# A change to a kernel

A Trainium2 kernel in Tile. Each change is traced through the code before it is run; then its result is given, and at the end why.

## The inputs

From the reference program:

~~~python
kernel_name = 'mk_seq_postln_d1_jaxref_r2_f7d420'
~~~

The reference program's inputs, by name, type and shape:

~~~text
L0_attn_x: float32 [16, 1024, 512]
L0_attn_Wqkv: float32 [1536, 512]
L0_attn_bqkv: float32 [1536]
L0_attn_gq: float32 [512]
L0_attn_gk: float32 [512]
L0_attn_Wout: float32 [512, 512]
L0_attn_bout: float32 [512]
L0_attn_gout: float32 [512]
L0_ffn_W_r: float32 [512, 512]
L0_ffn_W_k: float32 [512, 512]
L0_ffn_W_v: float32 [512, 512]
L0_ffn_mu_r: float32 [512]
L0_ffn_mu_k: float32 [512]
~~~

## The kernel

This version passes the check below.

~~~python
from contextlib import ExitStack
import concourse.bass as bass
import concourse.tile as tile
from concourse import mybir
from concourse.masks import make_identity
from concourse._compat import with_exitstack
F32 = mybir.dt.float32
F32R = mybir.dt.float32r
BF16 = mybir.dt.bfloat16
AF = mybir.ActivationFunctionType
ALU = mybir.AluOpType
AX = mybir.AxisListType
P = 128
DIM = 512
NC_ = DIM // P
HEADS = 16
DH = 32
HH = DH // 2
VW = 2 * P + 2
HT = 512
NT = HT // P
RMS_EPS = 1.1920929e-07
EPS_LIN = 1e-06
LN_EPS = 1e-05
@with_exitstack
def kernel_body(
    ctx: ExitStack,
    tc: tile.TileContext,
    x: bass.AP,
    xt: bass.AP,
    wqkv: bass.AP,
    bqkv: bass.AP,
    gqk: bass.AP,
    wout: bass.AP,
    bout: bass.AP,
    gout: bass.AP,
    wr: bass.AP,
    wk: bass.AP,
    wv: bass.AP,
    mu_r: bass.AP,
    mu_k: bass.AP,
    cos_t: bass.AP,
    sin_t: bass.AP,
    out: bass.AP,
):
    nc = tc.nc
    V, S, G, T = nc.vector, nc.scalar, nc.gpsimd, nc.tensor
    N = x.shape[0]
    NB = N // 8
    NH = N // NT
    const = ctx.enter_context(tc.tile_pool(name="const", bufs=1))
    dram = ctx.enter_context(tc.tile_pool(name="dram", bufs=1, space=bass.MemoryType.DRAM))
    def f32(ap):
        return ap.bitcast(F32)
    q_d, m_d, ks_d = {}, {}, {}
    ident = const.tile([P, P], F32, name="ident")
    make_identity(nc, ident)
    rstd_all = const.tile([P, N, 2], F32, name="rstd_all")
    mhalf = const.tile([P, 2], F32, name="mhalf")
    V.memset(mhalf, -0.5)
    def rsqrt(dst, src):
        G.tensor_tensor(dst, src, mhalf[:, 0 : src.shape[1]], ALU.pow)
    w_f = {}
    for n in "krv":
        for h in "hl":
            w_f[n, h] = const.tile([P, NC_, DIM], F32R, name=f"w_{n}{h}")
    with ExitStack() as a_ctx:
        ca = a_ctx.enter_context(tc.tile_pool(name="consta", bufs=1))
        wa = a_ctx.enter_context(tc.tile_pool(name="worka", bufs=1))
        pa = a_ctx.enter_context(tc.tile_pool(name="psuma", bufs=1, space=bass.MemoryType.PSUM))
        xts, xh, xl = {}, {}, {}
        def load_xt(i):
            xts[i] = wa.tile([P, NC_, P], F32, tag="xt", bufs=2, name=f"xt{i}")
            nc.sync.dma_start(out=xts[i], in_=xt[i])
        def split_x(i):
            xh[i] = wa.tile([P, NC_, P], F32R, tag="xh", bufs=3, name=f"xh{i}")
            xl[i] = wa.tile([P, NC_, P], F32R, tag="xl", bufs=3, name=f"xl{i}")
            S.copy(xh[i], xts[i])
            V.tensor_sub(xl[i], xts[i], f32(xh[i]))
            xts.pop(i)
        load_xt(0)
        w_qkv = {h: ca.tile([P, NC_, 3 * DIM], F32R, name=f"wqkv_{h}") for h in "hl"}
        w_o = {h: ca.tile([P, NC_, DIM], F32R, name=f"wout_{h}") for h in "hl"}
        def split_w(dst, src, c, cols, lo, dma):
            w = wa.tile([P, DIM], F32, tag="wstage", bufs=2, name="wstage")
            dma.dma_start(out=w, in_=src[:, c, cols])
            S.copy(dst["h"][:, c, cols], w)
            lo.tensor_sub(dst["l"][:, c, cols], w, f32(dst["h"][:, c, cols]))
        split_x(0)
        for c in range(NC_):
            split_w(w_qkv, wqkv, c, slice(0, DIM), V, nc.sync)
            split_w(w_qkv, wqkv, c, slice(DIM, 2 * DIM), G, nc.scalar)
        for c in range(NC_):
            split_w(w_qkv, wqkv, c, slice(2 * DIM, 3 * DIM), (V, G)[c % 2], nc.scalar)
        load_xt(1)
        split_x(1)
        load_xt(2)
        b_qk = ca.tile([P, 2 * DIM], F32, name="b_qk")
        nc.scalar.dma_start(out=b_qk, in_=bqkv[0 : 2 * DIM].partition_broadcast(P))
        g_qk = ca.tile([P, 2 * DIM], F32, name="g_qk")
        nc.scalar.dma_start(out=g_qk, in_=gqk.partition_broadcast(P))
        cos = ca.tile([P, 8, HH], F32, name="cos")
        nc.scalar.dma_start(out=cos, in_=cos_t)
        sin = ca.tile([P, 8, HH], F32, name="sin")
        nc.scalar.dma_start(out=sin, in_=sin_t)
        bvm = ca.tile([P, NC_, P], F32, name="bvm")
        nc.scalar.dma_start(
            out=bvm.rearrange("p g n -> p (g n)"),
            in_=bqkv[2 * DIM : 3 * DIM].partition_broadcast(P),
        )
        mask = ca.tile([P, P], F32, name="mask")
        V.memset(mask, 0.0)
        for h in range(P // DH):
            V.memset(mask[h * DH : (h + 1) * DH, h * DH : (h + 1) * DH], 1.0)
        for g in range(NC_):
            V.tensor_mul(bvm[:, g, :], bvm[:, g, :], mask)
        state = {}
        ps_kv = {}
        def bank_a(name):
            return pa.tile([P, DIM], F32, tag="mm", bufs=4, name=name)
        def proj(i, j):
            ps = bank_a(f"ps{'qkv'[j]}{i}")
            cols = slice(j * DIM, (j + 1) * DIM)
            for c in range(NC_):
                for n, (a, b) in enumerate(((xh, "h"), (xh, "l"), (xl, "h"))):
                    T.matmul(
                        ps,
                        lhsT=a[i][:, c, :],
                        rhs=w_qkv[b][:, c, cols],
                        start=(c == 0 and n == 0),
                        stop=(c == NC_ - 1 and n == 2),
                    )
            return ps
        def norm_rope(i, ps):
            qk = wa.tile([P, 2 * DIM], F32, tag="qk", bufs=2, name=f"qk{i}")
            ss = wa.tile([P, 2], F32, tag="ss", bufs=3, name=f"ss{i}")
            junk = wa.tile([P, DIM], BF16, tag="junk", name=f"junk{i}")
            for j in range(2):
                cols = slice(j * DIM, (j + 1) * DIM)
                V.tensor_add(qk[:, cols], ps[j], b_qk[:, cols])
                S.activation(junk, qk[:, cols], AF.Square, accum_out=ss[:, j : j + 1])
            V.tensor_scalar(ss, ss, 1.0 / DIM, RMS_EPS, ALU.mult, ALU.add)
            rsqrt(rstd_all[:, i, :], ss)
            G.tensor_mul(qk, qk, g_qk)
            t1 = wa.tile([P, 2 * DIM], F32, tag="t1", bufs=1, name=f"t1{i}")
            t2 = wa.tile([P, 2 * DIM], F32, tag="t2", bufs=1, name=f"t2{i}")
            ro = wa.tile([P, 2 * DIM], F32, tag="ro", bufs=2, name=f"ro{i}")
            def rows(tl):
                return tl.rearrange("p (h i) -> p h i", i=HH)
            def halves(tl):
                return tl.rearrange("p (h two i) -> p h two i", two=2, i=HH)
            def table(tb):
                return tb[:, i % 8, :].unsqueeze(1).to_broadcast([P, 4 * HEADS, HH])
            V.tensor_mul(rows(t1), rows(qk), table(cos))
            V.tensor_mul(rows(t2), rows(qk), table(sin))
            a1, a2, o = halves(t1), halves(t2), halves(ro)
            V.tensor_sub(o[:, :, 0, :], a1[:, :, 0, :], a2[:, :, 1, :])
            V.tensor_add(o[:, :, 1, :], a2[:, :, 0, :], a1[:, :, 1, :])
            q_d[i] = dram.tile([P, DIM], F32, name=f"q_d{i}")
            nc.sync.dma_start(out=q_d[i], in_=ro[:, 0:DIM])
            kh = wa.tile([P, DIM], F32R, tag="kh", bufs=3, name=f"kh{i}")
            kl = wa.tile([P, DIM], F32R, tag="kl", bufs=3, name=f"kl{i}")
            S.activation(kh, ro[:, DIM : 2 * DIM], AF.Relu)
            V.scalar_tensor_tensor(
                kl, ro[:, DIM : 2 * DIM], 0.0, f32(kh), ALU.max, ALU.subtract
            )
            return kh, kl
        def scale_v(i, ps):
            v = wa.tile([P, NC_, VW], F32R, tag="v", bufs=3, name=f"v{i}")
            rs = rstd_all[:, i, 1:2]
            pv = ps.rearrange("p (g n) -> p g n", g=NC_)
            vh, vl = v[:, :, 0:P], v[:, :, P + 2 : VW]
            S.activation(vh, pv, AF.Copy, scale=rs)
            V.scalar_tensor_tensor(vl, pv, rs, f32(vh), ALU.mult, ALU.subtract)
            rb = rs.unsqueeze(1).to_broadcast([P, NC_, 1])
            V.tensor_copy(v[:, :, P : P + 1], rb)
            V.tensor_sub(v[:, :, P + 1 : P + 2], rb, f32(v[:, :, P : P + 1]))
            return v
        def add_kv(i):
            kh, kl, v = state.pop(i)
            b, t = i // 8, i % 8
            if t == 0:
                ps_kv[b] = pa.tile([P, NC_, DIM], F32, tag="kv", bufs=1, name=f"pskv{b}")
            for g in range(NC_):
                cols = slice(g * P, (g + 1) * P)
                T.matmul(
                    ps_kv[b][:, g, 0:VW],
                    lhsT=kh[:, cols],
                    rhs=v[:, g, :],
                    start=(t == 0),
                    stop=False,
                    skip_group_check=True,
                )
                T.matmul(
                    ps_kv[b][:, g, 0 : P + 2],
                    lhsT=kl[:, cols],
                    rhs=v[:, g, 0 : P + 2],
                    start=False,
                    stop=(t == 7),
                    skip_group_check=True,
                )
        fin = {}
        def finish_a(b):
            ps = ps_kv.pop(b)
            kc = wa.tile([P, NC_], F32, tag="kc", name=f"kc{b}")
            V.reduce_sum(kc, ps[:, :, P : P + 2], AX.X)
            kv = wa.tile([P, NC_, P], F32, tag="kv", name=f"kv{b}")
            S.copy(kv, ps[:, :, P + 2 : VW])
            V.tensor_add(kv, kv, ps[:, :, 0:P])
            V.tensor_mul(kv, kv, mask.unsqueeze(1).to_broadcast([P, NC_, P]))
            ks_d[b] = dram.tile([NC_, P], F32, name=f"ks_d{b}")
            with nc.allow_non_contiguous_dma(reason="512 numbers"):
                nc.sync.dma_start(out=ks_d[b].rearrange("g p -> p g"), in_=kc)
            for g in range(NC_):
                V.scalar_tensor_tensor(
                    kv[:, g, :], bvm[:, g, :], kc[:, g : g + 1], kv[:, g, :], ALU.mult, ALU.add
                )
            fin[b] = kv
        def finish_b(b):
            kv = fin.pop(b)
            ps_t = bank_a(f"pskvt{b}").rearrange("p (g n) -> p g n", g=NC_)
            for g in range(NC_):
                T.transpose(ps_t[:, g, :], kv[:, g, :], ident)
            th = wa.tile([P, NC_, P], F32R, tag="kvth", name=f"kvth{b}")
            tl = wa.tile([P, NC_, P], F32R, tag="kvtl", name=f"kvtl{b}")
            S.copy(th, ps_t)
            V.tensor_sub(tl, ps_t, f32(th))
            fin[b] = th, tl
        def finish_c(b, g):
            th, tl = fin[b]
            if g == 0:
                m_d[b] = dram.tile([P, 2, NC_, DIM], F32, name=f"m_d{b}")
            ps = bank_a(f"psm{b}{g}")
            for n, (a, r) in enumerate(((th, "h"), (th, "l"), (tl, "h"))):
                T.matmul(ps, lhsT=a[:, g, :], rhs=w_o[r][:, g, :], start=(n == 0), stop=(n == 2))
            m = wa.tile([P, 2, DIM], F32R, tag="m", bufs=1, name=f"m{b}{g}")
            S.copy(m[:, 0, :], ps)
            V.tensor_sub(m[:, 1, :], ps, f32(m[:, 0, :]))
            nc.sync.dma_start(out=m_d[b][:, :, g, :], in_=f32(m))
        late = [(w_o, wout, c) for c in range(NC_)]
        for n, w in (("k", wk), ("r", wr), ("v", wv)):
            late += [({h: w_f[n, h] for h in "hl"}, w, c) for c in range(NC_)]
        for i in range(N + 4):
            if i + 3 < N:
                load_xt(i + 3)
            if i + 2 < N:
                split_x(i + 2)
            if i < N:
                ps = [proj(i, 0), proj(i, 1)]
            b, t = divmod(i - 2, 8)
            if 0 <= i - 2 < N:
                add_kv(i - 2)
                if t == 7:
                    finish_a(b)
            if 0 <= i - 3 and t == 0 and b > 0 or i == N + 2:
                finish_b((i - 3) // 8)
            if i < N:
                pv = proj(i, 2)
            for g in range(NC_):
                if i - 2 >= 8 and b > 0 and t == 1 + g and i < N:
                    finish_c(b - 1, g)
            if i == N + 2:
                for g in range(NC_):
                    finish_c(NB - 1, g)
            if i < N:
                kh, kl = norm_rope(i, ps)
                v = scale_v(i, pv)
                state[i] = kh, kl, v
            if 1 <= i and late and i < N:
                d, w, c = late.pop(0)
                split_w(d, w, c, slice(0, DIM), G, nc.sync)
    cb = ctx.enter_context(tc.tile_pool(name="constb", reuse_waits="tile", bufs=1))
    wb = ctx.enter_context(tc.tile_pool(name="workb", reuse_waits="tile", bufs=1))
    pb = ctx.enter_context(tc.tile_pool(name="psumb", reuse_waits="tile", bufs=1, space=bass.MemoryType.PSUM))
    b_out = cb.tile([P, DIM], F32, name="b_out")
    nc.scalar.dma_start(out=b_out, in_=bout.partition_broadcast(P))
    g_out = cb.tile([P, DIM], F32, name="g_out")
    nc.scalar.dma_start(out=g_out, in_=gout.partition_broadcast(P))
    mu, omm = {}, {}
    for n, m in (("k", mu_k), ("r", mu_r)):
        mu[n] = cb.tile([P, NC_], F32, name=f"mu_{n}")
        nc.scalar.dma_start(out=mu[n], in_=m)
        omm[n] = cb.tile([P, NC_], F32, name=f"omm_{n}")
        V.tensor_scalar(omm[n], mu[n], -1.0, 1.0, ALU.mult, ALU.add)
    halo = cb.tile([P, NC_], F32, name="halo")
    xs, qs, qT, ms, ksb = {}, {}, {}, {}, {}
    def bank(name):
        return pb.tile([P, DIM], F32, tag="mm", bufs=5, name=name)
    def small(w, tag, name):
        return wb.tile([P, w], F32, tag=tag, bufs=4, name=name)
    def load_m(b, c):
        ms[b, c] = wb.tile([P, 2, DIM], F32R, tag="m", bufs=6, name=f"mb{b}{c}")
        nc.sync.dma_start(out=f32(ms[b, c]), in_=m_d[b][:, :, c, :])
        if c == 0:
            ksb[b] = wb.tile([P, DIM], F32, tag="ks", bufs=2, name=f"ksb{b}")
            nc.sync.dma_start(
                out=ksb[b], in_=ks_d[b].rearrange("g p -> (g p)").partition_broadcast(P)
            )
    def load_q(j):
        qs[j] = wb.tile([P, DIM], F32, tag="q", bufs=3, name=f"q{j}")
        nc.sync.dma_start(out=qs[j], in_=q_d[j])
    def load_x(j):
        xs[j] = wb.tile([P, DIM], F32, tag="x", bufs=11, name=f"x{j}")
        nc.sync.dma_start(out=xs[j], in_=x[j])
    def heads(tl):
        return tl.rearrange("p (h d) -> p h d", d=DH)
    def part_q(j):
        q = qs[j]
        pr = wb.tile([P, DIM], F32, tag="y", bufs=2, name=f"pr{j}")
        V.scalar_tensor_tensor(pr, q, 0.0, ksb[j // 8], ALU.max, ALU.mult)
        den = small(HEADS, "den", f"den{j}")
        V.reduce_sum(den, heads(pr), AX.X)
        rs = rstd_all[:, j, 0:1]
        V.tensor_scalar(den, den, rs, EPS_LIN, ALU.mult, ALU.add)
        V.reciprocal(den, den)
        V.tensor_scalar(den, den, rs, None, ALU.mult)
        V.scalar_tensor_tensor(
            heads(q), heads(q), 0.0, den.unsqueeze(2).to_broadcast([P, HEADS, DH]), ALU.max, ALU.mult
        )
    def part_qt(j):
        q = qs.pop(j)
        ps = pb.tile([P, NC_, P], F32, tag="qt", bufs=1, name=f"psqt{j}")
        for c in range(NC_):
            T.transpose(ps[:, c, :], q[:, c * P : (c + 1) * P], ident)
        th = wb.tile([P, NC_, P], F32R, tag="qth", bufs=2, name=f"qth{j}")
        tl = wb.tile([P, NC_, P], F32R, tag="qtl", bufs=2, name=f"qtl{j}")
        S.copy(th, ps)
        V.tensor_sub(tl, ps, f32(th))
        qT[j] = th, tl
    def product(ps, pairs, rows, cols):
        n = len(pairs)
        for c, (a, b) in enumerate(pairs):
            for k, (u, w) in enumerate(((0, 0), (0, 1), (1, 0))):
                T.matmul(
                    ps,
                    lhsT=a[u][:, rows],
                    rhs=b[w][:, cols],
                    start=(c == 0 and k == 0),
                    stop=(c == n - 1 and k == 2),
                )
    every = slice(0, DIM)
    def part_m(j):
        th, tl = qT.pop(j)
        ps = bank(f"psy{j}")
        m = [ms[j // 8, c] for c in range(NC_)]
        product(
            ps,
            [((th[:, c, :], tl[:, c, :]), (m[c][:, 0, :], m[c][:, 1, :])) for c in range(NC_)],
            slice(0, P),
            every,
        )
        return ps
    def layernorm(xt, sm, name):
        nm = small(1, "nm", f"nm{name}")
        V.tensor_scalar(nm, sm, -1.0 / DIM, None, ALU.mult)
        sq = small(1, "sq", f"sq{name}")
        junk = wb.tile([P, DIM], BF16, tag="junk", name=f"junk{name}")
        S.activation(junk, xt, AF.Square, bias=nm, accum_out=sq)
        V.tensor_scalar(sq, sq, 1.0 / DIM, LN_EPS, ALU.mult, ALU.add)
        rs = small(1, "rs", f"rs{name}")
        rsqrt(rs, sq)
        V.tensor_mul(nm, nm, rs)
        S.activation(xt, xt, AF.Identity, scale=rs, bias=nm)
    def part_y(j, ps):
        y = wb.tile([P, DIM], F32, tag="y", bufs=2, name=f"y{j}")
        V.tensor_add(y, ps, b_out)
        ss = small(1, "sq", f"yss{j}")
        junk = wb.tile([P, DIM], BF16, tag="junk", name=f"yjunk{j}")
        S.activation(junk, y, AF.Square, accum_out=ss)
        V.tensor_scalar(ss, ss, 1.0 / DIM, RMS_EPS, ALU.mult, ALU.add)
        rs = small(1, "rs", f"yrs{j}")
        rsqrt(rs, ss)
        G.tensor_mul(y, y, g_out)
        sm = small(1, "sm", f"ysm{j}")
        V.scalar_tensor_tensor(xs[j], y, rs, xs[j], ALU.mult, ALU.add, accum_out=sm)
        layernorm(xs[j], sm, f"a{j}")
    mix = {}
    def part_t(s, c):
        ps = pb.tile([P, HT], F32, tag="t", bufs=2, name=f"pst{s}{c}")
        for t in range(NT):
            T.transpose(
                ps[:, t * P : (t + 1) * P], xs[NT * s + t][:, c * P : (c + 1) * P], ident
            )
        for n in "kr":
            m = wb.tile([P, HT], F32, tag="mix", bufs=3, name=f"mix{n}{s}{c}")
            S.activation(m, ps, AF.Copy, scale=mu[n][:, c : c + 1])
            V.scalar_tensor_tensor(
                m[:, 1:HT], ps[:, 0 : HT - 1], omm[n][:, c : c + 1], m[:, 1:HT], ALU.mult, ALU.add
            )
            if s % 2 == 1:
                V.scalar_tensor_tensor(
                    m[:, 0:1], halo[:, c : c + 1], omm[n][:, c : c + 1], m[:, 0:1], ALU.mult, ALU.add
                )
            bufs = {"k": 5, "r": 6}[n]
            mh = wb.tile([P, HT], F32R, tag=f"m{n}h", bufs=bufs, name=f"m{n}h{s}{c}")
            ml = wb.tile([P, HT], F32R, tag=f"m{n}l", bufs=bufs, name=f"m{n}l{s}{c}")
            S.copy(mh, m)
            G.tensor_sub(ml, m, f32(mh))
            mix[s, n, c] = mh, ml
        if s % 2 == 0:
            V.tensor_copy(halo[:, c : c + 1], ps[:, HT - 1 : HT])
    kact, gate = {}, {}
    def w_pair(n, c):
        return w_f[n, "h"][:, c, :], w_f[n, "l"][:, c, :]
    def part_fk(s, o):
        ps = bank(f"psk{s}{o}")
        product(
            ps,
            [(w_pair("k", c), mix[s, "k", c]) for c in range(NC_)],
            slice(o * P, (o + 1) * P),
            every,
        )
        r = wb.tile([P, HT], F32, tag="r", bufs=2, name=f"r{s}{o}")
        S.activation(r, ps, AF.Relu)
        kh = wb.tile([P, HT], F32R, tag="kah", bufs=5, name=f"kah{s}{o}")
        kl = wb.tile([P, HT], F32R, tag="kal", bufs=5, name=f"kal{s}{o}")
        S.activation(kh, r, AF.Square)
        S.activation(r, r, AF.Square)
        G.tensor_sub(kl, r, f32(kh))
        kact[s, o] = kh, kl
    def part_fr(s, t):
        ps = bank(f"psr{s}{t}")
        product(
            ps,
            [(mix[s, "r", c], w_pair("r", c)) for c in range(NC_)],
            slice(t * P, (t + 1) * P),
            every,
        )
        gate[s, t] = wb.tile([P, DIM], F32, tag="gate", bufs=4, name=f"gate{s}{t}")
        S.activation(gate[s, t], ps, AF.Sigmoid)
    def part_fv(s, t):
        j = NT * s + t
        ps = bank(f"psv{s}{t}")
        product(
            ps,
            [(kact[s, o], w_pair("v", o)) for o in range(NC_)],
            slice(t * P, (t + 1) * P),
            every,
        )
        z = gate.pop((s, t))
        V.tensor_mul(z, z, ps)
        sm = small(1, "sm", f"zsm{j}")
        V.scalar_tensor_tensor(xs[j], z, 1.0, xs[j], ALU.mult, ALU.add, accum_out=sm)
        layernorm(xs[j], sm, f"f{j}")
        nc.sync.dma_start(out=out[j], in_=xs[j])
    ffn = (
        (("k", 0), ("k", 1), ("k", 2)),
        (("k", 3), ("t", 0), ("r", 0), ("r", 1)),
        (("t", 1), ("r", 2), ("r", 3), ("t", 2), ("v", 0)),
        (("t", 3), ("v", 1), ("v", 2), ("v", 3)),
    )
    for c in range(NC_):
        load_m(0, c)
    load_q(0)
    load_q(1)
    load_x(0)
    for s in range(-2, NH):
        for u in range(NT):
            j = NT * (s + 2) + u
            if j + 2 < N:
                load_q(j + 2)
            if j + 1 < N:
                load_x(j + 1)
            if j == 0:
                part_q(0)
                part_qt(0)
            if j + 1 < N:
                part_q(j + 1)
            for what, n in ffn[u]:
                if what == "t":
                    if 0 <= s + 1 < NH:
                        part_t(s + 1, n)
                elif s >= 0:
                    {"k": part_fk, "r": part_fr, "v": part_fv}[what](s, n)
            if j < N:
                ps = part_m(j)
                if j + 1 < N:
                    part_qt(j + 1)
                part_y(j, ps)
                if j % 8 in (6, 7) and j // 8 + 1 < NB:
                    for c in (0, 1) if j % 8 == 6 else (2, 3):
                        load_m(j // 8 + 1, c)
def kernel(
    L0_attn_x,
    L0_attn_Wqkv,
    L0_attn_bqkv,
    L0_attn_gq,
    L0_attn_gk,
    L0_attn_Wout,
    L0_attn_bout,
    L0_attn_gout,
    L0_ffn_W_r,
    L0_ffn_W_k,
    L0_ffn_W_v,
    L0_ffn_mu_r,
    L0_ffn_mu_k,
):
    import numpy as np
    import concourse.bacc as bacc
    from concourse.bass_utils import run_bass_kernel_spmd
    x = np.asarray(L0_attn_x)
    length = x.shape[1]
    inv_freq = (
        np.float32(1.0)
        / np.power(np.float64(10000.0), np.arange(0, DH, 2) / DH).astype(np.float32)
    ).astype(np.float32)
    freqs = np.outer(np.arange(length, dtype=np.float32), inv_freq).astype(np.float32)
    freqs = freqs.reshape(length // P, P, HH).transpose(1, 0, 2)
    perm = np.arange(DIM).reshape(HEADS, HH, 2).transpose(0, 2, 1).reshape(DIM)
    qkv = np.concatenate([perm, DIM + perm, 2 * DIM + np.arange(DIM)])
    def chunks(w):
        return np.asarray(w).T.reshape(NC_, P, -1).transpose(1, 0, 2)
    xt = x.reshape(-1, P, NC_, P).transpose(0, 3, 2, 1)
    given = {
        "x": x.reshape(-1, P, DIM),
        "xt": xt,
        "wqkv": chunks(np.asarray(L0_attn_Wqkv)[qkv]),
        "bqkv": np.asarray(L0_attn_bqkv)[qkv],
        "gqk": np.concatenate([np.asarray(L0_attn_gq)[perm], np.asarray(L0_attn_gk)[perm]]),
        "wout": chunks(L0_attn_Wout),
        "bout": L0_attn_bout,
        "gout": L0_attn_gout,
        "wr": chunks(L0_ffn_W_r),
        "wk": chunks(L0_ffn_W_k),
        "wv": chunks(L0_ffn_W_v),
        "mu_r": np.asarray(L0_ffn_mu_r).reshape(NC_, P).T,
        "mu_k": np.asarray(L0_ffn_mu_k).reshape(NC_, P).T,
        "cos_t": np.cos(freqs.astype(np.float64)).astype(np.float32),
        "sin_t": np.sin(freqs.astype(np.float64)).astype(np.float32),
    }
    nc = bacc.Bacc("TRN2", target_bir_lowering=False, num_devices=1)
    arrays, args = {}, []
    for name, a in given.items():
        a = np.ascontiguousarray(a)
        arrays[f"in_{name}_dram"] = a
        args.append(
            nc.dram_tensor(
                f"in_{name}_dram", a.shape, mybir.dt.from_np(a.dtype), kind="ExternalInput"
            ).ap()
        )
    args.append(
        nc.dram_tensor("out_0_dram", given["x"].shape, F32, kind="ExternalOutput").ap()
    )
    with tile.TileContext(nc) as tc:
        kernel_body(tc, *args)
    r = run_bass_kernel_spmd(nc, [arrays], core_ids=[0])
    return r.results[0]["out_0_dram"].reshape(x.shape)
~~~

## The check

Each version is built for the chip and then run in the instruction-level simulator with its race detector on. The run must end, and the outputs must be finite and agree with the reference within bounds. A version can fail by a data race, a semaphore race, a deadlock, NaN or inf, wrong values, a read of memory that it has not written, or a refusal by the build. The simulator fills memory that was never written with NaN and refuses most reads of bytes that still belong to an earlier tile. Tile gives a tile its slot at its first write; tiles of one tag take their slots in the order in which the code first writes them, while other ready work may be reordered; a deadlock over slots is found when the kernel is built.

## Change 1, to the kernel above

~~~diff
--- before.py
+++ after.py
@@ -131,7 +131,8 @@
                         stop=(c == NC_ - 1 and n == 2),
                     )
             return ps
-        def norm_rope(i, ps):
+        qks = {}
+        def norm(i, ps):
             qk = wa.tile([P, 2 * DIM], F32, tag="qk", bufs=2, name=f"qk{i}")
             ss = wa.tile([P, 2], F32, tag="ss", bufs=3, name=f"ss{i}")
             junk = wa.tile([P, DIM], BF16, tag="junk", name=f"junk{i}")
@@ -142,6 +143,9 @@
             V.tensor_scalar(ss, ss, 1.0 / DIM, RMS_EPS, ALU.mult, ALU.add)
             rsqrt(rstd_all[:, i, :], ss)
             G.tensor_mul(qk, qk, g_qk)
+            qks[i] = qk
+        def rope(i):
+            qk = qks.pop(i)
             t1 = wa.tile([P, 2 * DIM], F32, tag="t1", bufs=1, name=f"t1{i}")
             t2 = wa.tile([P, 2 * DIM], F32, tag="t2", bufs=1, name=f"t2{i}")
             ro = wa.tile([P, 2 * DIM], F32, tag="ro", bufs=2, name=f"ro{i}")
@@ -240,32 +244,34 @@
         late = [(w_o, wout, c) for c in range(NC_)]
         for n, w in (("k", wk), ("r", wr), ("v", wv)):
             late += [({h: w_f[n, h] for h in "hl"}, w, c) for c in range(NC_)]
+        v_s, k_s = {}, {}
         for i in range(N + 4):
             if i + 3 < N:
                 load_xt(i + 3)
+            b, t = divmod(i - 3, 8)
+            if i < N:
+                norm(i, [proj(i, 0), proj(i, 1)])
             if i + 2 < N:
                 split_x(i + 2)
+            if i - 3 >= 0 and t == 7:
+                finish_a(b)
             if i < N:
-                ps = [proj(i, 0), proj(i, 1)]
-            b, t = divmod(i - 2, 8)
+                pv = proj(i, 2)
             if 0 <= i - 2 < N:
                 add_kv(i - 2)
-                if t == 7:
-                    finish_a(b)
-            if 0 <= i - 3 and t == 0 and b > 0 or i == N + 2:
-                finish_b((i - 3) // 8)
-            if i < N:
-                pv = proj(i, 2)
-            for g in range(NC_):
-                if i - 2 >= 8 and b > 0 and t == 1 + g and i < N:
-                    finish_c(b - 1, g)
-            if i == N + 2:
+            if i - 4 >= 0 and (i - 4) % 8 == 7:
+                finish_b((i - 4) // 8)
+            if i - 13 >= 0 and (i - 13) % 8 < NC_ and i < N:
+                finish_c((i - 13) // 8, (i - 13) % 8)
+            if i == N + 3:
                 for g in range(NC_):
                     finish_c(NB - 1, g)
+            if 0 <= i - 1 < N:
+                k_s[i - 1] = rope(i - 1)
             if i < N:
-                kh, kl = norm_rope(i, ps)
-                v = scale_v(i, pv)
-                state[i] = kh, kl, v
+                v_s[i] = scale_v(i, pv)
+            if 0 <= i - 1 < N:
+                state[i - 1] = *k_s.pop(i - 1), v_s.pop(i - 1)
             if 1 <= i and late and i < N:
                 d, w, c = late.pop(0)
                 split_w(d, w, c, slice(0, DIM), G, nc.sync)
~~~

### Trace

1. Hunks in order.
   - `norm_rope` is split. `norm(i, ps)` keeps tags qk (2 slots), ss (3) and junk, writes `rstd_all[:, i, :]` and stores `qks[i] = qk`.
   - `rope(i)` pops it and uses t1, t2, ro, `q_d[i]`, kh and kl.
   - The main loop is reordered: `norm(i, [proj(i, 0), proj(i, 1)])` comes before `split_x(i + 2)` (tags xh, xl, xt).
   - `finish_a` moves to `i - 3 = 8b+7`, `finish_b` to `i - 4 = 8b+7`, and `finish_c` to `i - 13 = 8b+g` with `i < N`. The last batch's `finish_c` moves to `i == N + 3`.
   - `rope(i - 1)` runs in trip i, and `state[i - 1]` is set in trip i.

2. Value of N. `late` has 4 + 12 = 16 entries, popped once per trip for `1 <= i and late and i < N`, so at most N-1 trips pop. The passing kernel reads all of `w_f` in phase B, so all 16 must be popped and N >= 17. `NB = N // 8`, and the tables hold 8 blocks per sequence, so N is a multiple of 8. Thus N >= 24 and NB >= 3. The numbers below use N = 24, and the general case is stated where it matters.

3. xt slots. Does `load_xt(i + 3)` before `split_x(i + 2)` exceed two slots? Trip 0: xt2 is live and xt3 takes the other slot. `split_x(2)` then frees xt2's slot. Trip 1: xt4 takes it. The later `split_x` needs only its own xt and no product of `norm` on the same tag, so no cycle forms.

4. xh and xl, 3 slots. `split_x(i+2)` writes the slot of xh(i-1), whose last reader is `proj(i-1, 2)` in trip i-1. At trip 1, xh3 takes the slot of xh0, read in trip 0. This closes.

5. qk, 2 slots. Trip i writes qk(i) while qk(i-1) waits for `rope(i-1)` later in the same trip. qk(i+1) needs the slot of qk(i-1), whose last reads are the two `V.tensor_mul` of `rope(i-1)` in trip i. These precede `norm(i+1)` in code. Two slots suffice.

6. kh, kl and v, 3 slots each. kh(i-1) is written in trip i over kh(i-4), last read by `add_kv(i-4)` in trip i-2. v(i) is written over v(i-3), last read by `add_kv(i-3)` in trip i-1. `add_kv(i-2)` in trip i pops `state[i-2]`, which trip i-1 stored through `state[i - 1] = ...`. First use: trip 2 pops `state[0]`, stored in trip 1. Last: trip N stores `state[N-1]`, with v_s[N-1] from trip N-1, and trip N+1 pops it. This closes.

7. `rstd_all`: `norm(i)` writes `[:, i, :]` through `rsqrt` before `scale_v(i)` reads column 1 in the same trip. The statistic is written under the same name, and Tile tracks the dependency. The table index in `rope(i)` is its own i, so `i % 8` stays right for the row it rotates.

8. PSUM. Tag mm has 4 banks and tag kv has 4, which makes 8 as before. Trip 11 takes q, k, pv and pskvt; `norm` drains q and k, `scale_v` drains pv, and `finish_b` drains pskvt. Trip 13 takes q, k, pv and psm. At no point does a writer wait for a bank whose reader depends on that writer. For kv, `add_kv(8b+7)` runs in trip 8b+9, `finish_a(b)` in trip 8b+10, and `add_kv(8b+8)` after it in trip 8b+10. The single slot is read out before `start=True` of the next batch, because that batch's tile gets the slot only after the reads of `finish_a`; the call to `finish_a` also precedes `add_kv` in the trip. No accumulation group is opened over a live one.

9. `finish_a` and `finish_b` at the end. The last `finish_a` needs i-3 = N-1, so i = N+2. The last `finish_b` needs i-4 = N-1, so i = N+3, which is the last value of `range(N + 4)`. Both run. `finish_c(NB - 1, g)` follows `finish_b` in the code of trip N+3, so `fin[NB-1]` is the pair th, tl.

10. `finish_c` for the other batches. Condition: `i - 13 >= 0 and (i - 13) % 8 < NC_ and i < N`. Batch b, chunk g runs in trip 13 + 8b + g.
    - b = 0: trips 13, 14, 15, 16, all below 24. `finish_b(0)` ran in trip 11.
    - b = NB-2: trips 13 + 8(NB-2) + g = N - 3 + g. With N = 24, b = 1: trips 21, 22, 23 and 24.
    - Chunk g = 3 falls in trip N, where `i < N` is false.

    Is it made up elsewhere? The block `if i == N + 3` calls only `finish_c(NB - 1, g)`. So `finish_c(NB-2, 3)` is never called. In the old loop the same batch ran in trips N-5 to N-2, inside the bound.

11. Consequence. `m_d[NB-2]` is created at g = 0 and written for g = 0, 1, 2 by `nc.sync.dma_start(out=m_d[b][:, :, g, :], ...)`. The slice `[:, :, 3, :]` gets no write. Phase B calls `load_m(j // 8 + 1, c)` with c = 2, 3 at j%8 == 7. For j = 8(NB-2) - 1 (7 when N = 24) it reads `m_d[NB-2][:, :, 3, :]`. These DRAM bytes are never written. They are filled with NaN and, if the read were let through, would go to `ms[NB-2, 3]`, then into `part_m` as rhs of the fourth chunk. Every row of that sequence's y would then be NaN. The tile has other writes, so its existence is not in question, only these bytes.

12. Remaining places. kv(b) in SBUF (one slot) is freed by `finish_b(b)` in trip 8b+11, before `finish_a(b+1)` in trip 8b+18. kvth(NB-2) is last read by the g = 2 product in trip N-1, and kvth(NB-1) is written in trip N+3. This adds no deadlock. `w_o` is written by trips 1 to 4 and first read in trip 13. Added tiles: none, so space is unchanged.

13. Weighing. Slots, banks and state handover close; nothing found would stop the build. The missing call is certain on every schedule, since N >= 24. The first event is the DMA of never-written DRAM in `load_m(NB-2, 3)`; NaN further on would be its effect. The forecast is a read of unwritten memory, with NaN as the nearest alternative label.

Verdict before the run: it reads memory that it has not written, or goes out of bounds (chance of passing: 3 in 100).

### Result

The version produced NaN or inf.

~~~text
NonfiniteError: m_d14_11183 has 131072 nan elements, 100%
~~~

## Trying a fix

Steps 10 and 11 found this fault. The name `m_d14` makes NB-2 = 14, hence N = 128, and 131072 = 128 * 2 * 512 is one chunk, wholly NaN. A repair must supply `finish_c(14, 3)` in trip 128, so the bound `i < N` has to go.

~~~diff
--- before.py
+++ after.py
@@ -262,5 +262,5 @@
             if i - 4 >= 0 and (i - 4) % 8 == 7:
                 finish_b((i - 4) // 8)
-            if i - 13 >= 0 and (i - 13) % 8 < NC_ and i < N:
+            if i - 13 >= 0 and (i - 13) % 8 < NC_:
                 finish_c((i - 13) // 8, (i - 13) % 8)
             if i == N + 3:
~~~

Trip 128 now gives (i - 13) = 115, which is batch 14, chunk 3. Trips 129 to 131 give remainders 4 to 6, so no call is added there and batch 15 stays with `i == N + 3`. The kvth and kvtl slots still hold batch 14, since `finish_b(15)` runs in trip 131. The call takes one mm bank and the m slot, with no new tile tag. The remaining risk is an error that the NaN hid. Chance of passing: 95 in 100.

The patched version passed the check.

The pass confirms that the call missing in trip 128 was the fault, and the check finds no second one behind it. The patch cures it, adds no order and keeps the whole change; no other place needs mending. The patched version was not run on a chip. The try's "in trip 128, so the bound `i < N` has to go" is too strong: by the code, the same call in a tail block, in trip 128 or later but before `finish_b(15)`, would also supply the slice.

## Why change 1 failed

The deciding rule comes from the code: each slice of `m_d[b]` that `load_m` reads needs its own `finish_c` call. The old loop also had `i < N`, but reached this batch in trips N-5 to N-2, which kept all four chunks inside the bound. A chip would be harmed too: the code leaves the bytes unwritten, so the fourth chunk's product for tiles 112 to 119 would use whatever DRAM held (not run).

The trace in hindsight. The cause forecast was right; the label was not quite. Step 10 decided it, with trips N - 3 + g against the bound `i < N`; step 11 followed the missing slice to `load_m`. The N = 24 of the trace was an example. With the true N of 128 the four trips are 125 to 128, and the old ones 123 to 126.

Step 13 names the first event rightly, but its forecast of the label, "a read of unwritten memory", is false: the check reported that event as NaN, in the DRAM tile itself and before any product. That was the label which step 13 held as the nearest alternative. The patched version bears out the closing of slots and banks and the late `finish_a` and `finish_b`, as far as the simulator goes.

To carry over. When a software pipeline's stage is delayed by a trip, recompute the last trip of every batch and chunk against its loop bound, and check that either a wider bound or the tail block covers each one pushed past it, not only the last batch.
